# A change to a kernel

A Trainium2 kernel in Tile for eight cores. Each change is traced through the code before it is run; then its result is given, and at the end why.

## The inputs

From the reference program:

~~~python
kernel_name = 'mk_seq_postln_d1_jaxref_r4_80f470'
~~~

The reference program's inputs, by name, type and shape, before any split over the cores:

~~~text
L0_attn_x: bfloat16 [1, 4096, 256]
L0_attn_Wq: bfloat16 [256, 256]
L0_attn_Aq: bfloat16 [256, 8]
L0_attn_Bq: bfloat16 [8, 256]
L0_attn_Wk: bfloat16 [256, 256]
L0_attn_Ak: bfloat16 [256, 8]
L0_attn_Bk: bfloat16 [8, 256]
L0_attn_Wv: bfloat16 [256, 256]
L0_attn_Av: bfloat16 [256, 8]
L0_attn_Bv: bfloat16 [8, 256]
L0_attn_Wp: bfloat16 [256, 256]
L0_ffn_Wg: bfloat16 [256, 8]
L0_ffn_W1: bfloat16 [8, 256, 1024]
L0_ffn_b1: bfloat16 [8, 1024]
L0_ffn_W2: bfloat16 [8, 1024, 256]
L0_ffn_b2: bfloat16 [8, 256]
~~~

## The kernel

This version passes the check below. Parts that the changes do not touch are left out, as marked.

~~~python
import numpy as np
import ml_dtypes
import concourse.bass as bass
import concourse.tile as tile
from concourse import mybir
F32 = mybir.dt.float32
BF16 = mybir.dt.bfloat16
U32 = mybir.dt.uint32
ALU = mybir.AluOpType
ACT = mybir.ActivationFunctionType
AX = mybir.AxisListType
ENG = mybir.EngineType
GROUP = [list(range(8))]
T, D, H, E, HID = 4096, 256, 16, 8, 1024
CAP = 1076.0
EXTRA = 100
DUM = 256
SLOPES = [2.0 ** (-0.5 * (i + 1)) for i in range(H)]
WIN = [min(32, int(np.ceil(87.4 / s / 128.0))) for s in SLOPES]
def input_shard_spec():
    return {}
class Fill:
    def __init__(self):
        self.items, self.now, self.banks, self.credit = [], 0, 0, 0.0
    def add(self, gen):
        it = [gen, 0]
        self.items.append(it)
        return it
    def step(self, budget, nbank):
        self.now += 1
        self.banks = 0
        self.credit = min(self.credit + budget, 1500)
        while self.credit > 0 and self.banks < nbank:
            it = next((i for i in self.items if i[1] <= self.now), None)
            if it is None:
                return
            self.credit -= self.pull(it)
    def pull(self, it):
        try:
            r = next(it[0])
        except StopIteration:
            self.items.remove(it)
            return 0
        if r < 0:
            it[1] = self.now - r
            return 0
        return r
    def drain(self, it):
        while it in self.items:
            self.pull(it)
    def drain_all(self):
        while self.items:
            self.drain(self.items[0])
def kernel(tc, ins, outs):
    nc = tc.nc
    bf = ml_dtypes.bfloat16
    pid = nc.partition_id()
    x, out = ins["L0_attn_x"], outs[0]
    p = np.arange(128)[:, None]
    t16 = np.arange(16)[None, :]
    mc_np = np.zeros((8, 128, 24), np.float32)
    for c in range(8):
        mc_np[c, :, :16] = (8 * t16 + c >= p)
        mc_np[c, :, 16:16 + c] = 1.0
    c_mc = nc.inline_tensor(mc_np.astype(bf), name="c_mc")
    j = (np.arange(32)[None, :] * 128 + np.arange(128)[:, None]).astype(np.float64)
    w_np = np.exp(-j[:, :, None] * np.array(SLOPES)[None, None, :])
    w_np = np.where(w_np < 1.2e-38, 0.0, w_np).astype(np.float32).reshape(128, 512)
    cb_np = np.zeros((128, 528), np.float32)
    for g in range(8):
        cb_np[16 * g:16 * g + 16, 520 + g] = 1.0
    cb_np[:, 392:520] = np.arange(128)[None]
    cb_np[:, 0:128] = np.eye(128)
    cb_np[:, 128:256] = (np.arange(128)[:, None] < np.arange(128)[None, :])
    cb_np[:, 256:384] = 1.0
    for a in range(4):
        cb_np[:, 384 + a] = ((np.arange(128) % 64) // 16 == a)
    c_b = nc.inline_tensor(cb_np.astype(bf), name="c_b")
    c_w = nc.inline_tensor(w_np.astype(bf), name="c_w")
    sel_np = np.zeros((128, 1024), np.float32)
    sel_np[0:8] = np.kron(np.eye(8), np.ones((1, 128)))
    c_sel = nc.inline_tensor(sel_np.astype(bf), name="c_sel")
    cf_np = np.zeros((128, 136), np.float32)
    cf_np[:, 0:128] = np.eye(128)
    cf_np[:, 128:136] = np.arange(8)[None]
    c_f = nc.inline_tensor(cf_np, name="c_f")
    from contextlib import ExitStack
    with ExitStack() as outer, ExitStack() as es:
        sb = lambda name, bufs=1: es.enter_context(tc.sbuf_pool(name=name, bufs=bufs))
        cst = outer.enter_context(tc.sbuf_pool(name="cst", bufs=1))
        big = sb("big")
        xin = sb("xin", 1)
        wk = sb("wk", 2)
        ppool = sb("ppool", 3)
        pb = sb("pb", 2)
        one = sb("one", 1)
        pS = es.enter_context(tc.psum_pool(name="pS", bufs=2))
        pO = es.enter_context(tc.psum_pool(name="pO", bufs=1))
        pM = es.enter_context(tc.psum_pool(name="pM", bufs=2))
        es.enter_context(tc.manual_schedule(engines={ENG.PE, ENG.Activation}))
        fill = Fill()
        wide = {"on": False, "half": None, "n": 0}
        def mm(dt=F32):
            fill.banks += 1
            if wide["on"] and dt == F32:
                wide["n"] += 1
                if wide["n"] % 3:
                    if wide["half"] is None:
                        wide["half"] = pS.tile([128, 2, 512], F32, name="S")
                        h = wide["half"][:, 0, :]
                    else:
                        h = wide["half"][:, 1, :]
                        wide["half"] = None
                    return h
            return pM.tile([128, 512], dt, name="mm")
        def ctile(shape, dt, name):
            return cst.tile(shape, dt, name=name)
        pdiag = [big.tile([128, 2, 4, 128], BF16, name="pd%d" % i) for i in range(8)]
        cb = ctile([128, 528], BF16, "cb")
        nc.sync.dma_start(out=cb[:], in_=c_b[:, :])
        iota128 = cb[:, 392:520]
        identb, ustrict, ones_b, bdm = cb[:, 0:128], cb[:, 128:256], cb[:, 256:384], cb[:, 384:388]
        xl = ctile([128, 4, 256], BF16, "xl")
        xq = x[0].rearrange("(q t c) d -> c t q d", t=128, c=8)
        xv = x[0].rearrange("(m k p) d -> m p k d", p=128, k=8)
        xp = [None] * 4
        hpt = big.tile([128, 4, 8, 256], BF16, name="hp")
        hp = [hpt[:, i] for i in range(4)]
        dw = big.tile([128, 8, 128], BF16, name="dw")
        yy = big.tile([128, 8, 256], BF16, name="yy")
        xTs = [yy[:, 4 * i:4 * i + 4, :].rearrange("p (k a) n -> p k (a n)", k=2) for i in range(2)]
        xTs.append(dw[:].rearrange("p (k a) n -> p k (a n)", k=2))
        wnat = {n: hpt[:, 0, 2 * i:2 * i + 2, :] for i, n in enumerate("qkvp")}
        xlT = hpt[:, 1, 0:4, :].rearrange("p (k a) n -> p k (a n)", k=2)
        anat = ctile([128, 2, 3, 8], BF16, "anat")
        bnat = ctile([8, 3, 256], BF16, "bnat")
        def load_w(eng, n):
            eng.dma_start(out=wnat[n], in_=ins["L0_attn_W" + n][:, :].rearrange("(k p) i -> p k i", p=128))
        def load_ab(eng, i):
            with nc.allow_non_contiguous_dma(reason="small lora factors"):
                eng.dma_start(out=anat[:, :, i, :], in_=ins["L0_attn_A" + "qkv"[i]][:, :].rearrange("(k p) r -> p k r", p=128))
                eng.dma_start(out=bnat[:, i, :], in_=ins["L0_attn_B" + "qkv"[i]][:, :])
        def load_piece(m, halves=1):
            xp[m] = xin.tile([128, 8, 256], BF16, name="xp")
            n = 8 // halves
            for h in range(halves):
                nc.sync.dma_start(out=xp[m][:, h * n:(h + 1) * n], in_=xv[m][:, h * n:(h + 1) * n])
        for i in range(8):
            nc.gpsimd.memset(pdiag[i][:], 0.0)
        load_w(nc.sync, "k")
        load_ab(nc.scalar, 1)
        load_ab(nc.scalar, 0)
        xp[0] = xin.tile([128, 8, 256], BF16, name="xp")
        nc.sync.dma_start(out=xp[0][:, 0:4], in_=xv[0][:, 0:4])
        load_w(nc.sync, "q")
        nc.sync.dma_start(out=xl[:], in_=xq[bass.ds(pid, 1)].rearrange("o t q d -> (o t) q d"))
        load_ab(nc.scalar, 2)
        load_w(nc.sync, "v")
        wtab = ctile([128, 8, 16], BF16, "wtab")
        nc.scalar.dma_start(out=wtab[:], in_=c_w[:, 0:128].rearrange("p (k h) -> p k h", h=16))
        nc.sync.dma_start(out=xp[0][:, 4:8], in_=xv[0][:, 4:8])
        mc = ctile([128, 24], BF16, "mc")
        nc.gpsimd.dma_start(out=mc[:], in_=c_mc[bass.ds(pid, 1)].rearrange("o p t -> (o p) t"))
        mask, cless = mc[:, 0:16], mc[:, 16:24]
        xg = big.tile([128, 8, 2, 128], BF16, name="xg")
        xk = xg[:, 0:4].rearrange("p e k n -> p e (k n)")
        xo = x[0].rearrange("(m k p) d -> k p m d", p=128, k=8)
        nc.sync.dma_start(out=xk, in_=xo[bass.ds(pid, 1)].rearrange("o p m d -> (o p) m d"))
        wo = ctile([128, 3, 16], BF16, "wo")
        with nc.allow_non_contiguous_dma(reason="small"):
            nc.scalar.dma_start(out=wo[:], in_=c_w[:, :].rearrange("p (m k h) -> k p m h", k=8, h=16)[bass.ds(pid, 1)].rearrange("o p m h -> (o p) m h")[:, 1:4, :])
        load_w(nc.sync, "p")
        cf = ctile([128, 136], F32, "cf")
        nc.sync.dma_start(out=cf[:], in_=c_f[:, :])
        ident, iota8 = cf[:, 0:128], cf[:, 128:136]
        wg = ctile([128, 2, 8], BF16, "wg")
        b1n = ctile([128, 1024], BF16, "b1n")
        nc.gpsimd.memset(b1n[:], 0.0)
        sel = ctile([128, 8, 128], BF16, "sel")
        nc.sync.dma_start(out=sel[:], in_=c_sel[:, :].rearrange("p (e n) -> p e n", e=8))
        b2n = ctile([8, 256], BF16, "b2n")
        with nc.allow_non_contiguous_dma(reason="small"):
            nc.sync.dma_start(out=wg[:], in_=ins["L0_ffn_Wg"][:, :].rearrange("(k p) e -> p k e", p=128))
        nc.sync.dma_start(out=b1n[0:8, :], in_=ins["L0_ffn_b1"][:, :])
        nc.sync.dma_start(out=b2n[:], in_=ins["L0_ffn_b2"][:, :])
        w1 = cst.tile([128, 8, 2, 1024], BF16, name="w1")
        w2 = cst.tile([128, 8, 8, 256], BF16, name="w2")
        def load_ffn():
            for e in range(0, 8, 2):
                nc.sync.dma_start(out=w1[:, e:e + 2], in_=ins["L0_ffn_W1"][e:e + 2].rearrange("e (k p) h -> p e k h", p=128))
            for e in range(0, 8, 2):
                nc.sync.dma_start(out=w2[:, e:e + 2], in_=ins["L0_ffn_W2"][e:e + 2].rearrange("e (c p) d -> p e c d", p=128))
        wgf = ctile([128, 2, 8], F32, "wgf")
        eps = ctile([128, 1], F32, "eps")
        nc.vector.memset(eps[:], -0.5)
        econ = ctile([128, 1], F32, "econ")
        nc.vector.memset(econ[:], float(np.e))
        warm = ctile([128, 1], F32, "warm")
        nc.scalar.activation(out=warm[:], in_=eps[:], func=ACT.Exp)
        KT = [big.tile([128, 1024], BF16, name="KT%d" % s) for s in range(2)]
        V = big.tile([128, 8, 288], BF16, name="V")
        kvs = big.tile([128, 3, 544], BF16, name="kvs")
        kva = [big.tile([128, 8, 544], BF16, name="kva%d" % m) for m in range(3)]
        nc.gpsimd.memset(V[:, :, 272:288], 0.0)
        nc.gpsimd.memset(kvs[:, :, 528:544], 0.0)
        def K_of(s, g, kt):
            if kt < 8:
                return KT[s][64 * g:64 * g + 64, kt * 128:(kt + 1) * 128]
            return kva[kt // 8 - 1][64 * g:64 * g + 64, kt % 8, s * 128:(s + 1) * 128]
        def V_of(u, kt, h):
            if kt < 8:
                return V[64 * u:64 * u + 64, kt, 17 * h:17 * h + 32]
            return kva[kt // 8 - 1][64 * u:64 * u + 64, kt % 8, 256 + 17 * h:288 + 17 * h]
        Qbd = [big.tile([128, 4, 4, 128], BF16, name="Qbd%d" % s) for s in range(2)]
        aT = ctile([8, 3, 256], BF16, "aT")
        wT = {n: ctile([128, 2, 256], BF16, "wT" + n) for n in "qkvp"}
        def prep_a(i):
            ps = mm()
            for k in range(2):
                nc.tensor.matmul(ps[0:8, k * 128:(k + 1) * 128], lhsT=anat[:, k, i, :], rhs=identb, start=True, stop=True)
            nc.vector.tensor_scalar(out=aT[:, i, :], in0=ps[0:8, 0:256], scalar1=2.0, scalar2=None, op0=ALU.mult)
        def prep_w(n):
            i = "qkvp".index(n)
            ps = mm()
            for ki in range(2):
                for ko in range(2):
                    o = ps[:, ki * 256 + ko * 128: ki * 256 + (ko + 1) * 128]
                    nc.tensor.matmul(o, lhsT=wnat[n][:, ko, ki * 128:(ki + 1) * 128], rhs=identb, start=True, stop=(n == "p"), skip_group_check=True)
                    if n != "p":
                        nc.tensor.matmul(o, lhsT=bnat[:, i, ki * 128:(ki + 1) * 128], rhs=aT[:, i, ko * 128:(ko + 1) * 128], start=False, stop=True, skip_group_check=True)
            if n in "qk":
                for ki in range(2):
                    nc.vector.tensor_copy(
                        wT[n][:, ki, :].rearrange("p (s g a d) -> p s g a d", s=2, g=2, a=4),
                        ps[:, ki * 256:(ki + 1) * 256].rearrange("p (s a g d) -> p s g a d", s=2, g=2, a=4))
            else:
                nc.vector.tensor_copy(wT[n][:], ps[:].rearrange("p (k o) -> p k o", k=2))
        def tr4(dst, srcs):
            nn = len(srcs)
            for k in range(2):
                ps = mm(BF16)
                for n in range(nn):
                    nc.tensor.transpose(ps[:, n * 128:(n + 1) * 128], srcs[n][:, k * 128:(k + 1) * 128], identb)
                nc.vector.tensor_copy(dst[:, k, 0:nn * 128], ps[:, 0:nn * 128])
                yield 270
# ... lines 246 to 249 left out
        oh_t = big.tile([128, 8, 128], BF16, name="oh_t")
        ct_t = big.tile([128, 8, 128], BF16, name="ct_t")
        sqs = [t[:].rearrange("p (s a) n -> p s (a n)", s=2) for t in (oh_t, ct_t)]
        def norms():
            for i in range(2):
                for s in range(2):
                    ps = mm()
                    nc.tensor.matmul(ps[0:8, :], lhsT=cb[:, 520:528], rhs=sqs[i][:, s, :], start=True, stop=True)
                    nc.vector.tensor_reduce(out=stt[0:8, 2 * i + s:2 * i + s + 1], in_=ps[0:8, :], op=ALU.max, axis=AX.X)
                    yield 270
        def q_heads(q0, nq):
            for s in range(2):
                ps = mm()
                for k in range(2):
                    nc.tensor.matmul(ps[:, 0:nq * 128], lhsT=wT["q"][:, k, s * 128:(s + 1) * 128], rhs=xlT[:, k, q0 * 128:(q0 + nq) * 128], start=(k == 0), stop=(k == 1))
                nc.scalar.activation(out=sqs[0][:, s, q0 * 128:(q0 + nq) * 128], in_=ps[:, 0:nq * 128], func=ACT.Square)
                for q in range(nq):
                    nc.vector.tensor_tensor(
                        out=Qbd[s][:, q0 + q], in0=ps[:, q * 128:(q + 1) * 128].unsqueeze(1).to_broadcast([128, 4, 128]),
                        in1=bdm.unsqueeze(2).to_broadcast([128, 4, 128]), op=ALU.mult)
                yield 530
# ... lines 271 to 316 left out
        kdone = {}
        def attention_groups(qt):
            groups = []
            nd = [[], []]
            for g in range(2):
                for kt in range(8 * qt):
                    for s in range(2):
                        for a in range(4):
                            if kt < WIN[8 * s + 2 * a + g]:
                                nd[g].append((s, kt, a))
            n = max(len(nd[0]), len(nd[1]))
            for i in range(0, n, 4):
                groups.append((None, [nd[0][i:i + 4], nd[1][i:i + 4]]))
            for s, r in [(s, 4 * hf + r) for hf in range(2) for s in range(2) for r in range(4)]:
                    kt = 8 * qt + r
                    a0 = [a for a in range(4) if kt < WIN[8 * s + 2 * a + 1]]
                    if a0:
                        groups.append((r, [[(s, kt, a) for a in a0], [(s, kt, a) for a in a0]]))
            total = sum(len(b) for _, bl in groups for b in bl)
            st = {"started": [False, False], "done": 0, "total": total, "O": None, "qt": qt}
            return [(st, r, bl, i == len(groups) - 1) for i, (r, bl) in enumerate(groups)]
        def do_qk(st, r, bl, last):
            qt = st["qt"]
            for b in bl:
                for (s, kt, a) in b:
                    f = proj.get(kt // 4)
                    while f is not None and f in fill.items and kdone.get(kt // 4, 0) < 2:
                        fill.pull(f)
            if qt:
                fill.drain(proj["own"])
                fill.drain(proj["q"])
            S = pS.tile([128, 2, 512], F32, name="S")
            wd = 128 if r is None else 128 - 16 * r
# ... lines 350 to 352 left out
            while i[0] < len(bl[0]) or i[1] < len(bl[1]):
                for g in range(2):
# ... lines 355 to 360 left out
                    nc.tensor.matmul(S[:, g, i[g] * wd:e * wd].rearrange("p (n w) -> p n w", w=wd),
                                     lhsT=K_of(s, g, kt),
                                     rhs=Qbd[s][64 * g:64 * g + 64, qt, a:a + e - i[g], c0:128], start=True, stop=True, skip_group_check=True)
                    i[g] = e
            return S
        def do_exp(S, st, r, bl, last):
            wd = 128 if r is None else 128 - 16 * r
            c0 = 128 - wd
            if r is None:
                P = ppool.tile([128, 2, 4, 128], BF16, name="P")
            else:
                P = pdiag[r]
# ... lines 373 to 385 left out
        def do_av(P, st, r, bl, last):
            for b in bl:
                for (s, kt, a) in b:
                    f = proj.get(kt // 4)
                    if f is not None and f in fill.items:
                        fill.drain(f)
            if st["O"] is None:
                st["O"] = [pO.tile([128, 512], F32, name="O%d" % u) for u in range(2)]
            for g in range(2):
                for i, (s, kt, a) in enumerate(bl[g]):
                    h = 8 * s + 2 * a + g
                    st["done"] += 1
                    for u in range(2):
                        nc.tensor.matmul(st["O"][u][:, h * 32:(h + 1) * 32], lhsT=P[64 * u:64 * u + 64, g, i, :], rhs=V_of(u, kt, h),
                                         start=not st["started"][u], stop=(st["done"] == st["total"]), skip_group_check=True)
                        st["started"][u] = True
        def layernorm(src, dst):
            st = wk.tile([128, 6], F32, name="st")
            nc.vector.bn_stats(out=st[:], in_=src)
            mv = wk.tile([128, 2], F32, name="mv")
            nc.vector.bn_aggr(out=mv[:], in_=st[:])
            rs = wk.tile([128, 1], F32, name="rs")
            nc.vector.tensor_scalar(out=rs[:], in0=mv[:, 1:2], scalar1=1e-5, scalar2=None, op0=ALU.add)
            nc.gpsimd.tensor_tensor(out=rs[:], in0=rs[:], in1=eps[:], op=ALU.pow)
            nc.vector.tensor_scalar(out=dst, in0=src, scalar1=mv[:, 0:1], scalar2=rs[:], op0=ALU.subtract, op1=ALU.mult)
# ... lines 411 to 413 left out
        PE, DV, AC = nc.tensor, nc.vector, nc.scalar
        pe_n = [PE.shape_register(e) for e in range(8)]
        dv_n2 = [DV.shape_register(e) for e in range(8)]
        dv_n4 = [DV.shape_register(8 + e) for e in range(8)]
        ac_n8 = [AC.shape_register(8 + e) for e in range(8)]
        yT = big.tile([128, 8, 2, 128], BF16, name="yT")
        nc.gpsimd.memset(yT[:], 0.0)
        def post(qt, O):
            tail = qt == 3
            Ov = [o[:, :].rearrange("p (h d) -> p h d", h=16)[:, :, 0:17] for o in O]
            o0 = one.tile([128, 16, 17], F32, name="o0")
            (nc.scalar.copy if tail else nc.vector.tensor_copy)(o0[:], Ov[0])
            o1 = one.tile([128, 16, 17], F32, name="o1")
            nc.vector.tensor_tensor(out=o1[:], in0=o0[:], in1=Ov[1], op=ALU.add)
            rl = wk.tile([128, 16], F32, name="rl")
            nc.vector.reciprocal(rl[:], o1[:, :, 16])
            nc.vector.tensor_reduce(out=rm[:, qt:qt + 1], in_=rl[:], op=ALU.max, axis=AX.X)
            on = one.tile([128, 16, 16], BF16, name="on")
            nc.vector.tensor_tensor(out=on[:], in0=o1[:, :, 0:16], in1=rl[:].unsqueeze(2).to_broadcast([128, 16, 16]), op=ALU.mult)
            yield -3
            oT = one.tile([128, 2, 128], BF16, name="oT")
# ... lines 435 to 443 left out
            r1 = one.tile([128, 256], F32, name="r1")
            nc.vector.tensor_tensor(out=r1[:], in0=ps[:, 0:256], in1=xl[:, qt, :], op=ALU.add)
            yield 270
            yield -2
# ... lines 448 to 450 left out
            r1T = one.tile([128, 2, 128], F32, name="r1T")
            nc.vector.tensor_copy(r1T[:], ps[:, 0:256].rearrange("p (k t) -> p k t", k=2))
            st = wk.tile([128, 6], F32, name="st")
            nc.vector.bn_stats(out=st[:], in_=r1[:])
            mv = wk.tile([128, 2], F32, name="mv")
            nc.vector.bn_aggr(out=mv[:], in_=st[:])
            rs = wk.tile([128, 1], F32, name="rs")
            nc.vector.tensor_scalar(out=rs[:], in0=mv[:, 1:2], scalar1=1e-5, scalar2=None, op0=ALU.add)
# ... lines 459 to 464 left out
            lg = wk.tile([128, 8], F32, name="lg")
            nc.vector.tensor_copy(lg[:], ps[:, 0:8])
            v8 = wk.tile([128, 8], F32, name="v8")
            i8 = wk.tile([128, 8], U32, name="i8")
            nc.vector.max(out=v8[:], in_=lg[:])
            nc.vector.max_index(out=i8[:], in_max=v8[:], in_values=lg[:])
            i8f = wk.tile([128, 2], F32, name="i8f")
            nc.vector.tensor_copy(i8f[:], i8[:, 0:2])
            oh = wk.tile([128, 2, 8], F32, name="oh")
            for k in range(2):
                nc.vector.tensor_scalar(out=oh[:, k, :], in0=iota8, scalar1=i8f[:, k:k + 1], scalar2=None, op0=ALU.is_equal)
            pay = wk.tile([128, 16], BF16, name="pay")
# ... lines 477 to 483 left out
            allp = wk.tile([128, 8, nw], BF16, name="allp%d" % nw)
# ... lines 485 to 489 left out
            x1b = pb.tile([128, 256], BF16, name="x1b")
# ... lines 491 to 493 left out
            def decide():
                mx = wk.tile([128, 5], F32, name="mx")
# ... lines 496 to 501 left out
                sc = wk.tile([1, 8], F32, name="sc")
# ... lines 503 to 513 left out
            def finish(acc):
                ob = one.tile([128, 256], BF16, name="ob")
                layernorm(acc[:], ob[:])
                ob8 = wk.tile([128, 8, 256], BF16, name="ob8")
                with tc.collective(replica_groups=GROUP, shared_outs=[ob8[:]], sems=1) as cc:
                    (recv,) = cc.sems
                    cc.remote_dma_broadcast_einops(ob8[:], ob[:], remote_sem=recv, repeat="R p f -> S p R f")
                    cc.wait_inc(recv, 16, acquire=[ob8[:]])
                nc.sync.dma_start(out=out[0].rearrange("(q t c) d -> q t c d", t=128, c=8)[qt], in_=ob8[:])
            def capacity():
                sq = wk.tile([128, 8], BF16, name="sq")
                with nc.allow_low_precision(reason="counts up to 8 are exact"):
                    nc.vector.tensor_reduce(out=sq[:], in_=allh.rearrange("p c e -> p e c"), op=ALU.add, axis=AX.X)
                if qt == 0:
                    nc.vector.tensor_copy(srun[:, 0], sq[:])
                elif qt < 3:
                    nc.vector.tensor_tensor(out=srun[:, qt], in0=srun[:, qt - 1], in1=sq[:], op=ALU.add)
                cm = wk.tile([128, 8, 8], F32, name="cm")
                nc.vector.tensor_tensor(out=cm[:], in0=allh, in1=cless.unsqueeze(2).to_broadcast([128, 8, 8]), op=ALU.mult)
                own = wk.tile([128, 8], F32, name="own")
                nc.vector.tensor_reduce(out=own[:], in_=cm[:].rearrange("p c e -> p e c"), op=ALU.add, axis=AX.X)
                ps = mm()
                nc.tensor.matmul(ps[:, 0:8], lhsT=ustrict, rhs=sq[:], start=True, stop=(qt == 0))
                if qt:
                    nc.tensor.matmul(ps[:, 0:8], lhsT=ones_b, rhs=srun[:, qt - 1], start=False, stop=True)
                nc.vector.tensor_tensor(out=own[:], in0=ps[:, 0:8], in1=own[:], op=ALU.add)
                nc.vector.scalar_tensor_tensor(out=wf_ref[0][:], in0=own[:], scalar=CAP, in1=wf_ref[0][:], op0=ALU.is_lt, op1=ALU.mult)
            wf_ref = [None]
            def gates():
                df = wk.tile([128, 1], F32, name="df")
                nc.vector.tensor_scalar(out=df[:], in0=v8[:, 1:2], scalar1=v8[:, 0:1], scalar2=rs[:], op0=ALU.subtract, op1=ALU.mult)
                nc.gpsimd.tensor_tensor(out=df[:], in0=econ[:], in1=df[:], op=ALU.pow)
                gt = wk.tile([128, 2], F32, name="gt")
# ... lines 547 to 549 left out
                wf = wk.tile([128, 8], F32, name="wf")
                nc.vector.tensor_scalar(out=wf[:], in0=oh[:, 0, :], scalar1=gt[:, 0:1], scalar2=None, op0=ALU.mult)
                nc.vector.scalar_tensor_tensor(out=wf[:], in0=oh[:, 1, :], scalar=gt[:, 1:2], in1=wf[:], op0=ALU.mult, op1=ALU.add)
                x1 = pb.tile([128, 256], F32, name="x1")
# ... lines 554 to 556 left out
            if tail:
                wf, x1 = gates()
                hpd = hpt[:].rearrange("p a c n -> p (a c n)").rearrange("p (e c n) -> p e c n", e=8, c=8)
                x1T = one.tile([128, 2, 128], BF16, name="x1T")
# ... lines 561 to 564 left out
                acc = one.tile([128, 256], F32, name="acc")
                def up_all(e):
                    for c4 in range(2):
                        ps = mm()
                        for cc in range(4):
                            c = 4 * c4 + cc
                            for k in range(2):
                                nc.tensor.matmul(ps[:, cc * 128:(cc + 1) * 128], lhsT=w1[:, e, k, c * 128:(c + 1) * 128], rhs=x1T[:, k, :], start=(k == 0), stop=(k == 1), skip_group_check=True)
                        nc.vector.tensor_tensor(out=hpd[:, e, 4 * c4:4 * c4 + 4, :], in0=ps[:, :].rearrange("p (c t) -> p c t", c=4),
                                                in1=b1T[:, e * 8 + 4 * c4:e * 8 + 4 * c4 + 4].unsqueeze(2).to_broadcast([128, 4, 128]), op=ALU.add)
                    nc.scalar.activation(out=hpd[:, e], in_=hpd[:, e], func=ACT.Gelu_apprx_tanh)
                for e in range(11):
                    if e < 8:
                        up_all(e)
                    if e == 2:
# ... lines 580 to 582 left out
                        wfT = wk.tile([8, 128], BF16, name="wfT")
# ... lines 584 to 600 left out
            ci = wk.tile([1, 8], mybir.dt.int32, name="ci")
            nc.vector.tensor_scalar(out=ci[:], in0=ps[0:1, 8:16], scalar1=1.0, scalar2=128.0, op0=ALU.max, op1=ALU.min)
            rk = wk.tile([128, 8], F32, name="rk")
            nc.vector.scalar_tensor_tensor(out=rk[:], in0=ps[:, 0:8], scalar=1.0, in1=ohs, op0=ALU.add, op1=ALU.mult)
            rkb = wk.tile([128, 8], BF16, name="rkb")
# ... lines 606 to 610 left out
            why = "the counts are clamped to 1..128 just above"
            _, nv = nc.values_load_multi_w_load_instructions(ci[0:1, 0:8], engines=(ENG.PE, ENG.DVE, ENG.Activation), min_val=1, max_val=128,
                                                             skip_runtime_bounds_check_because=why)
            for q in range(0, 8, 4):
                sl = slice(q, q + 4)
                PE.move_shape(pe_n[sl], [((1, n),) for n in nv[sl]])
                DV.move_shape(dv_n2[sl], [((1, n), (128, 2)) for n in nv[sl]])
                DV.move_shape(dv_n4[sl], [((1, n), (128, 4)) for n in nv[sl]])
# ... lines 619 to 621 left out
            def gather(e0):
                ps = mm()
                psv = ps[:, :].rearrange("p (e k n) -> p e k n", e=2, k=2)
                for e in (e0, e0 + 1):
                    for k in range(2):
                        nc.tensor.matmul(psv[:, e - e0, k, :].shape_from_register(pe_n[e]), lhsT=x1b[:, k * 128:(k + 1) * 128],
                                         rhs=oh_t[:, e, :].shape_from_register(pe_n[e]), start=True, stop=True, skip_group_check=True)
                for e in (e0, e0 + 1):
                    nc.vector.tensor_copy(xg[:, e].shape_from_register(dv_n2[e]), psv[:, e - e0].shape_from_register(dv_n2[e]))
            def up(e):
                for c4 in range(2):
                    ps = mm()
                    psv = ps[:, :].rearrange("p (c n) -> p c n", c=4)
                    for cc in range(4):
                        c = 4 * c4 + cc
                        o = psv[:, cc, :].shape_from_register(pe_n[e])
                        nc.tensor.matmul(o, lhsT=b1n[:, c * 128:(c + 1) * 128], rhs=sel[:, e, :].shape_from_register(pe_n[e]), start=True, stop=False, skip_group_check=True)
                        for k in range(2):
                            nc.tensor.matmul(o, lhsT=w1[:, e, k, c * 128:(c + 1) * 128],
                                             rhs=xg[:, e, k, :].shape_from_register(pe_n[e]), start=False, stop=(k == 1), skip_group_check=True)
                    h = hpv[:, e, 4 * c4:4 * c4 + 4, :]
                    nc.vector.tensor_copy(h.shape_from_register(dv_n4[e]), psv.shape_from_register(dv_n4[e]))
                    yield 350
            def down(e0):
                ps = mm()
                psv = ps[:, :].rearrange("p (e k n) -> p e k n", e=2, k=2)
                for e in (e0, e0 + 1):
                    for db in range(2):
                        for c in range(8):
                            nc.tensor.matmul(psv[:, e - e0, db, :].shape_from_register(pe_n[e]), lhsT=w2[:, e, c, db * 128:(db + 1) * 128],
                                             rhs=hpv[:, e, c, :].shape_from_register(pe_n[e]), start=(c == 0), stop=(c == 7), skip_group_check=True)
                    yield 480
                for e in (e0, e0 + 1):
                    nc.vector.tensor_copy(yT[:, e].shape_from_register(dv_n2[e]), psv[:, e - e0].shape_from_register(dv_n2[e]))
            def turn(e0):
                ps = mm()
                for e in (e0, e0 + 1):
                    for db in range(2):
                        o = (e - e0) * 256 + db * 128
                        nc.tensor.matmul(ps[:, o:o + 128], lhsT=yT[:, e, db, :], rhs=identb, start=True, stop=True, skip_group_check=True)
                nc.vector.tensor_copy(yy[:, e0:e0 + 2, :], ps[:, :].rearrange("p (e d) -> p e d", e=2))
            def weights():
                capacity()
                nc.vector.tensor_tensor(out=dw[:], in0=identb.unsqueeze(1).to_broadcast([128, 8, 128]), in1=wf[:].unsqueeze(2).to_broadcast([128, 8, 128]), op=ALU.mult)
                yield 60
                yield -2
                ps = mm()
                nc.tensor.transpose(ps[0:8, 0:128], wf[:], ident)
                nc.vector.tensor_copy(wfT[:], ps[0:8, 0:128])
                for h in range(2):
                    ps = mm()
                    for q in range(4):
                        e = 4 * h + q
                        nc.tensor.matmul(ps[:, q * 128:(q + 1) * 128], lhsT=oh_t[:, e, :], rhs=dw[:, e, :], start=True, stop=True, skip_group_check=True)
                    nc.vector.tensor_copy(ct_t[:, 4 * h:4 * h + 4, :], ps[:, :].rearrange("p (e t) -> p e t", e=4))
                    yield 270
            wfT = wk.tile([8, 128], BF16, name="wfT")
            gather(0)
            yield 120
            for e in range(8):
                if e % 2 == 0 and e < 6:
                    gather(e + 2)
                    yield 120
                yield from up(e)
            yield -1
            for e in range(8):
                nc.scalar.activation(out=hpv[:, e].shape_from_register(ac_n8[e]), in_=hpv[:, e].shape_from_register(ac_n8[e]), func=ACT.Gelu_apprx_tanh)
            yield -1
            yield from weights()
            for e in range(0, 8, 2):
                yield from down(e)
                if e:
                    turn(e - 2)
                    yield 260
            yield -1
            turn(6)
            yield 260
            yield -1
            ps = mm()
            nc.tensor.matmul(ps[:, 0:256], lhsT=wfT[:], rhs=b2n[:], start=True, stop=False, skip_group_check=True)
            for e in range(8):
                nc.tensor.matmul(ps[:, 0:256], lhsT=ct_t[:, e, :], rhs=yy[:, e, :], start=False, stop=(e == 7), skip_group_check=True)
            acc = one.tile([128, 256], F32, name="acc")
            nc.vector.tensor_tensor(out=acc[:], in0=ps[:, 0:256], in1=x1[:], op=ALU.add)
            finish(acc)
            yield 1200
        wide["on"] = True
        p0 = project(0, 0)
        prep_a(1)
        prep_a(0)
        next(p0), next(p0)
        prep_w("k")
        prep_w("q")
        for k in range(2):
            ps = mm(BF16)
            nc.tensor.transpose(ps[:, 0:128], xl[:, 0, k * 128:(k + 1) * 128], identb)
            nc.vector.tensor_copy(xlT[:, k, 0:128], ps[:, 0:128])
        next(p0), next(p0)
        for _ in q_heads(0, 1):
            pass
        wide["on"] = False
        wide["half"] = None
        def v_first():
            prep_a(2)
            prep_w("v")
            yield 800
            yield from p0
        def q_rest():
            for k in range(2):
                ps = mm(BF16)
                for q in range(1, 4):
                    nc.tensor.transpose(ps[:, q * 128:(q + 1) * 128], xl[:, q, k * 128:(k + 1) * 128], identb)
                nc.vector.tensor_copy(xlT[:, k, 128:512], ps[:, 128:512])
                yield 200
            yield from q_heads(1, 3)
        proj[0] = fill.add(v_first())
        nc.gpsimd.tensor_copy(V[:, :, 0:272].rearrange("p k (h d) -> p k h d", d=17)[:, :, :, 16], wtab[:])
        nc.gpsimd.tensor_copy(kvs[:, :, 256:528].rearrange("p m (h d) -> p m h d", d=17)[:, :, :, 16], wo[:])
        def late_prep():
            nc.vector.tensor_copy(wgf[:], wg[:])
            prep_w("p")
            ps = mm()
            for c in range(8):
                nc.tensor.matmul(ps[:, c * 8:(c + 1) * 8], lhsT=b1n[:, c * 128:(c + 1) * 128], rhs=identb[:, 0:8], start=True, stop=True, skip_group_check=True)
            nc.vector.tensor_copy(b1T[:].rearrange("p (e c) -> p c e", e=8), ps[:, 0:64].rearrange("p (c e) -> p c e", c=8))
            ps = mm()
            for k in range(2):
                nc.tensor.matmul(ps[:, 0:8], lhsT=ones_b, rhs=wg[:, k, :], start=(k == 0), stop=(k == 1))
            for k in range(2):
                nc.vector.scalar_tensor_tensor(out=wgf[:, k, :], in0=ps[:, 0:8], scalar=-1.0 / 256, in1=wgf[:, k, :], op0=ALU.mult, op1=ALU.add)
            yield 600
        load_ffn()
        fill.add(late_prep())
        def chain(*gens):
            for g in gens:
                yield from g
        proj["own"] = fill.add(own_tiles())
        proj[1] = fill.add(project(0, 1))
        proj["q"] = fill.add(chain(q_rest(), norms()))
        def boundary(st):
            qt = st["qt"]
            if qt == 3:
                wide["on"] = True
            fill.add(post(qt, st["O"]))
        G = [g for qt in range(4) for g in attention_groups(qt)]
        S = {}
        for i in range(2):
            S[i] = do_qk(*G[i])
        for i in range(len(G)):
            P = do_exp(S.pop(i), *G[i])
            if i + 2 < len(G):
                S[i + 2] = do_qk(*G[i + 2])
            if i:
                do_av(Pprev, *G[i - 1])
                if G[i - 1][3]:
                    boundary(G[i - 1][0])
            Pprev = P
            r, bl = G[i][1], G[i][2]
            cols = max(len(bl[0]), len(bl[1])) * (128 if r is None else 128 - 16 * r)
            blocks = len(bl[0]) + len(bl[1])
            fill.step(180 + 1.67 * cols - 0.55 * cols - 30 * blocks + EXTRA, 2 if cols >= 256 else 1)
        do_av(Pprev, *G[-1])
        boundary(G[-1][0])
        fill.drain_all()
        es.close()
        bad = nc.values_load(flag[0:1, 0:1], min_val=0, max_val=1, skip_runtime_bounds_check_because="a comparison result, 0 or 1")
        with tc.If(bad != 0):
            safe_path(tc, nc, x, out, wT, cb, cf, wgf, b1T, b2n, w1, w2, eps, econ)
def safe_path(tc, nc, x, out, wT, cb, cf, wgf, b1T, b2n, w1, w2, eps, econ):
    identb, ustrict, ones_b = cb[:, 0:128], cb[:, 128:256], cb[:, 256:384]
    ident, iota8 = cf[:, 0:128], cf[:, 128:136]
    from contextlib import ExitStack
    with ExitStack() as es:
        sp = es.enter_context(tc.sbuf_pool(name="safe", bufs=1))
        pp = es.enter_context(tc.psum_pool(name="safep", bufs=1))
        KT = [sp.tile([128, 4096], BF16, name="sKT%d" % s) for s in range(2)]
        V = sp.tile([128, 32, 256], BF16, name="sV")
        dif = sp.tile([128, 4096], F32, name="sdif")
        sc = sp.tile([128, 4096], F32, name="ssc")
        P = sp.tile([128, 4096], BF16, name="sP")
        run = sp.tile([128, 8], F32, name="srun2")
        base = sp.tile([128, 1], F32, name="sbase")
        nc.vector.memset(run[:], 0.0)
        nc.gpsimd.iota(dif[:], pattern=[[-1, 4096]], base=0, channel_multiplier=1, allow_small_or_imprecise_dtypes=True)
        def t2(src, dt, idt, name):
            dst = sp.tile([128, 2, 128], dt, name=name)
            ps = pp.tile([128, 256], dt, name="tp" + ("b" if dt == BF16 else "f"))
            for k in range(2):
                nc.tensor.transpose(ps[:, k * 128:(k + 1) * 128], src[:, k * 128:(k + 1) * 128], idt)
            nc.vector.tensor_copy(dst[:], ps[:].rearrange("p (k t) -> p k t", k=2))
            return dst
        for i in range(32):
            xt = sp.tile([128, 256], BF16, name="sxt")
            nc.sync.dma_start(out=xt[:], in_=x[0][i * 128:(i + 1) * 128, :])
            xT = t2(xt, BF16, identb, "sxT")
            for s in range(2):
                ps = pp.tile([128, 512], F32, name="pa")
                for k in range(2):
                    nc.tensor.matmul(ps[:, 0:128], lhsT=wT["k"][:, k, s * 128:(s + 1) * 128], rhs=xT[:, k, :], start=(k == 0), stop=(k == 1))
                nc.vector.tensor_copy(KT[s][:, i * 128:(i + 1) * 128], ps[:, 0:128])
            ps = pp.tile([128, 512], F32, name="pa")
            for k in range(2):
                nc.tensor.matmul(ps[:, 0:256], lhsT=xT[:, k, :], rhs=wT["v"][:, k, :], start=(k == 0), stop=(k == 1))
            nc.vector.tensor_copy(V[:, i, :], ps[:, 0:256])
        with tc.For_i(0, 32, 1) as i:
            xt = sp.tile([128, 256], BF16, name="sx2")
            nc.sync.dma_start(out=xt[:], in_=x[0].rearrange("(t p) d -> t p d", p=128)[bass.ds(i, 1)].rearrange("o p d -> (o p) d"))
            xT = t2(xt, BF16, identb, "sxT2")
            Q = sp.tile([128, 2, 4, 128], BF16, name="sQ")
            for s in range(2):
                ps = pp.tile([128, 512], F32, name="pa")
                for k in range(2):
                    nc.tensor.matmul(ps[:, 0:128], lhsT=wT["q"][:, k, s * 128:(s + 1) * 128], rhs=xT[:, k, :], start=(k == 0), stop=(k == 1))
                nc.vector.tensor_tensor(out=Q[:, s], in0=ps[:, 0:128].unsqueeze(1).to_broadcast([128, 4, 128]),
                                        in1=cb[:, 384:388].unsqueeze(2).to_broadcast([128, 4, 128]), op=ALU.mult)
            on = sp.tile([128, 256], BF16, name="son")
            for h in range(H):
                s, a, g = h // 8, (h % 8) // 2, h % 2
                tmp = sp.tile([128, 512], F32, name="stmp")
                for b in range(8):
                    ks = slice(b * 512, (b + 1) * 512)
                    ps = pp.tile([128, 512], F32, name="pa")
                    nc.tensor.matmul(ps[:], lhsT=Q[64 * g:64 * g + 64, s, a, :], rhs=KT[s][64 * g:64 * g + 64, ks], start=True, stop=True)
                    nc.vector.tensor_scalar(out=tmp[:], in0=dif[:, ks], scalar1=0.0, scalar2=-1e30, op0=ALU.is_lt, op1=ALU.mult)
                    nc.vector.scalar_tensor_tensor(out=tmp[:], in0=dif[:, ks], scalar=SLOPES[h], in1=tmp[:], op0=ALU.mult, op1=ALU.add)
                    nc.vector.scalar_tensor_tensor(out=sc[:, ks], in0=ps[:], scalar=0.25, in1=tmp[:], op0=ALU.mult, op1=ALU.add)
                m = sp.tile([128, 1], F32, name="sm")
                nc.vector.tensor_reduce(out=m[:], in_=sc[:], op=ALU.max, axis=AX.X)
                nc.vector.tensor_scalar(out=m[:], in0=m[:], scalar1=-1.0, scalar2=None, op0=ALU.mult)
                l = sp.tile([128, 1], F32, name="sl")
                nc.scalar.activation(out=P[:], in_=sc[:], func=ACT.Exp, bias=m[:], scale=1.0, accum_out=l[:])
                nc.vector.reciprocal(l[:], l[:])
                po = pp.tile([128, 16], F32, name="po")
                for b in range(8):
                    pt = pp.tile([128, 512], BF16, name="pt")
                    for q in range(4):
                        nc.tensor.transpose(pt[:, q * 128:(q + 1) * 128], P[:, (4 * b + q) * 128:(4 * b + q + 1) * 128], identb)
                    PT = sp.tile([128, 512], BF16, name="sPT")
                    nc.vector.tensor_copy(PT[:], pt[:])
                    for q in range(4):
                        kt = 4 * b + q
                        nc.tensor.matmul(po[:], lhsT=PT[:, q * 128:(q + 1) * 128], rhs=V[:, kt, h * 16:(h + 1) * 16], start=(kt == 0), stop=(kt == 31))
                nc.vector.tensor_scalar(out=on[:, h * 16:(h + 1) * 16], in0=po[:], scalar1=l[:], scalar2=None, op0=ALU.mult)
            nc.vector.tensor_scalar(out=dif[:], in0=dif[:], scalar1=128.0, scalar2=None, op0=ALU.add)
            def ln(src, dst):
                st = sp.tile([128, 6], F32, name="sst")
                nc.vector.bn_stats(out=st[:], in_=src)
                mv = sp.tile([128, 2], F32, name="smv")
                nc.vector.bn_aggr(out=mv[:], in_=st[:])
                rs = sp.tile([128, 1], F32, name="srs")
                nc.vector.tensor_scalar(out=rs[:], in0=mv[:, 1:2], scalar1=1e-5, scalar2=None, op0=ALU.add)
                nc.gpsimd.tensor_tensor(out=rs[:], in0=rs[:], in1=eps[:], op=ALU.pow)
                nc.vector.tensor_scalar(out=dst, in0=src, scalar1=mv[:, 0:1], scalar2=rs[:], op0=ALU.subtract, op1=ALU.mult)
            oT = t2(on, BF16, identb, "soT")
            ps = pp.tile([128, 512], F32, name="pa")
            for k in range(2):
                nc.tensor.matmul(ps[:, 0:256], lhsT=oT[:, k, :], rhs=wT["p"][:, k, :], start=(k == 0), stop=(k == 1))
            r1 = sp.tile([128, 256], F32, name="sr1")
            nc.vector.tensor_tensor(out=r1[:], in0=ps[:, 0:256], in1=xt[:], op=ALU.add)
            x1 = sp.tile([128, 256], F32, name="sx1")
            ln(r1[:], x1[:])
            x1Tf = t2(x1, F32, ident, "sx1Tf")
            x1T = sp.tile([128, 2, 128], BF16, name="sx1T")
            nc.vector.tensor_copy(x1T[:], x1Tf[:])
            ps = pp.tile([128, 512], F32, name="pa")
            for k in range(2):
                nc.tensor.matmul(ps[:, 0:8], lhsT=x1Tf[:, k, :], rhs=wgf[:, k, :], start=(k == 0), stop=(k == 1))
            lg = sp.tile([128, 8], F32, name="slg")
            nc.vector.tensor_copy(lg[:], ps[:, 0:8])
            v8 = sp.tile([128, 8], F32, name="sv8")
            i8 = sp.tile([128, 8], U32, name="si8")
            nc.vector.max(out=v8[:], in_=lg[:])
            nc.vector.max_index(out=i8[:], in_max=v8[:], in_values=lg[:])
            i8f = sp.tile([128, 2], F32, name="si8f")
            nc.vector.tensor_copy(i8f[:], i8[:, 0:2])
            oh = sp.tile([128, 2, 8], F32, name="soh")
            for k in range(2):
                nc.vector.tensor_scalar(out=oh[:, k, :], in0=iota8, scalar1=i8f[:, k:k + 1], scalar2=None, op0=ALU.is_equal)
            ohs = sp.tile([128, 8], BF16, name="sohs")
            nc.vector.tensor_tensor(out=ohs[:], in0=oh[:, 0, :], in1=oh[:, 1, :], op=ALU.add)
            df = sp.tile([128, 1], F32, name="sdf")
            nc.vector.tensor_tensor(out=df[:], in0=v8[:, 1:2], in1=v8[:, 0:1], op=ALU.subtract)
            nc.gpsimd.tensor_tensor(out=df[:], in0=econ[:], in1=df[:], op=ALU.pow)
            gt = sp.tile([128, 2], F32, name="sgt")
# ... lines 906 to 908 left out
            wf = sp.tile([128, 8], F32, name="swf")
            nc.vector.tensor_scalar(out=wf[:], in0=oh[:, 0, :], scalar1=gt[:, 0:1], scalar2=None, op0=ALU.mult)
            nc.vector.scalar_tensor_tensor(out=wf[:], in0=oh[:, 1, :], scalar=gt[:, 1:2], in1=wf[:], op0=ALU.mult, op1=ALU.add)
            ps = pp.tile([128, 512], F32, name="pa")
            nc.tensor.matmul(ps[:, 0:8], lhsT=ustrict, rhs=ohs[:], start=True, stop=True, skip_group_check=True)
            nc.tensor.matmul(ps[:, 8:16], lhsT=ones_b, rhs=ohs[:], start=True, stop=True, skip_group_check=True)
            pos = sp.tile([128, 8], F32, name="spos")
# ... lines 916 to 918 left out
            psf = pp.tile([128, 256], F32, name="tpf")
            nc.tensor.transpose(psf[0:8, 0:128], wf[:], ident)
            wfT = sp.tile([8, 128], BF16, name="swfT")
            nc.vector.tensor_copy(wfT[:], psf[0:8, 0:128])
            ps = pp.tile([128, 512], F32, name="pa")
            nc.tensor.matmul(ps[:, 0:256], lhsT=wfT[:], rhs=b2n[:], start=True, stop=True)
            acc = sp.tile([128, 256], F32, name="sacc")
            nc.vector.tensor_tensor(out=acc[:], in0=ps[:, 0:256], in1=x1[:], op=ALU.add)
            for e in range(8):
                hp = sp.tile([128, 8, 128], BF16, name="shp")
                for c4 in range(2):
                    ps = pp.tile([128, 512], F32, name="pa")
# ... lines 931 to 937 left out
                ps = pp.tile([128, 512], F32, name="pa")
# ... lines 939 to 941 left out
            ob = sp.tile([128, 256], BF16, name="sob")
# ... lines 943 to 945 left out
~~~

## The check

Each version is built for the chip and then run in the instruction-level simulator with its race detector on. The run must end, and the outputs must be finite and agree with the reference within bounds. A version can fail by a data race, a semaphore race, a deadlock, NaN or inf, wrong values, a read of memory that it has not written, or a refusal by the build. The simulator fills memory that was never written with NaN and refuses most reads of bytes that still belong to an earlier tile. Tile gives a tile its slot at its first write; tiles of one tag take their slots in the order in which the code first writes them, while other ready work may be reordered; a deadlock over slots is found when the kernel is built.

## Change 1, to the kernel above

~~~diff
--- before.py
+++ after.py
@@ -97,7 +97,7 @@
         pS = es.enter_context(tc.psum_pool(name="pS", bufs=2))
         pO = es.enter_context(tc.psum_pool(name="pO", bufs=1))
         pM = es.enter_context(tc.psum_pool(name="pM", bufs=2))
-        es.enter_context(tc.manual_schedule(engines={ENG.PE, ENG.Activation}))
+        es.enter_context(tc.manual_schedule(engines={ENG.PE, ENG.Activation, ENG.DVE}))
         fill = Fill()
         wide = {"on": False, "half": None, "n": 0}
         def mm(dt=F32):
@@ -762,7 +762,7 @@
             qt = st["qt"]
             if qt == 3:
                 wide["on"] = True
-            fill.add(post(qt, st["O"]))
+            fill.pull(fill.add(post(qt, st["O"])))
         G = [g for qt in range(4) for g in attention_groups(qt)]
         S = {}
         for i in range(2):
~~~

### Trace

1. Hunk one adds `ENG.DVE` to the `manual_schedule` set, so VectorE instructions traced before `es.close()` keep code order. It touches no shape or index. Hunk two changes `boundary`: the `post` generator is pulled once when it is added. That emits its first segment (O0 and O1 in `pO`, tags `o0`, `o1`, `rl`, `on`, the column `rm[:, qt]`) at that point and leaves `it[1] = now + 3`.

2. `add` returns `it`, and `pull(it)` calls `next(it[0])`. The first yield is `yield -3`, so `r < 0`, `it[1] = self.now + 3` and 0 is returned. No `mm()` occurs before that yield, so neither `pM` nor the `wide` halves are touched. The call is legal.

3. Can hunk one lock O? `pO` has `bufs=1`, and `do_av` makes new O tiles when `st["O"] is None`. The new O0 and O1 need the old pair released, which needs `o0[:]` and `o1` to have read it. If `post` first ran from `fill.step`, those reads could be traced after VectorE evacuations that depend on PE work behind the new O matmul. That would be a cycle once VectorE is in code order. Here `boundary(G[i - 1][0])` follows the last `do_av` of the quarter, and the next quarter's `do_av` is in the following trip. Both reads precede the new first write in the code. Hunk two closes exactly this.

4. Trips: qt 0 has no off-diagonal blocks and 2×2×4 = 16 diagonal groups, so G[15] is its last. At i = 16, `do_qk(G[18])` is traced, then `do_av(G[15])`, then `post(0)` segment one; G[16]'s `do_av` comes at i = 17. In qt 1 the lists hold 47 and 51 blocks, giving 13 groups, and kt 8 to 15 add 3 + 8 diagonal ones: 24 groups. The last boundary follows `do_av(Pprev, *G[-1])`, before `drain_all`.

5. Can the early segment of `post(1)` meet an unread single-slot tile of `post(0)`? The `one` tags have one slot. `o0` and `o1` are read only inside segment one. `on` feeds `oT` in segment two, due three steps after boundary 0. 24 steps lie between the boundaries, and `own` and `q` were drained by `do_qk` at qt 1. So `post(0)` is far past `on` by then. Later quarters are longer.

6. `post(0)` may still be in its `down` work at boundary 1: its sixteen `up` yields cost 5600 and eight `down` yields 3840, against about 613 credit per full step. Can `post(1)` now overtake and overwrite `oh_t`, `ct_t` or the shape registers? `post(0)` is earlier in `items` and is chosen whenever ready. Only its two late `yield -1` gaps let `post(1)` in. The first can admit segment two; the second can admit at most the `r1` segment, which ends in `yield -2`. The writes of `oh_t` and `move_shape` come after the payload exchange. The lines there are partly left out, so their yields cannot be counted; nothing printed brings those writes into the gaps.

7. Rotating `wk` tags have two slots and `pb` two. With two posts alive, `wf`, `wfT`, `x1` and `x1b` need two. `rs` is also taken by `layernorm` in `finish`, but `post(0)`'s `rs` was last used in `gates`, before that. No third live holder is visible.

8. `down` keeps its `ps` across two yields of 480 before the copy. An `mm()` by another generator in between would need the other `pM` slot; the PE order was already fixed. The VectorE copy follows its PE writers, so code order adds only edges pointing backwards.

9. Cross-engine waits: `rs` goes VectorE, GpSimd `pow`, VectorE, in code order. Each such `pow` reads only what VectorE wrote earlier in the code, so a VectorE op waiting there does not block what that `pow` needs. On eight cores the same code order holds, so each payload is produced before any VectorE consumer of the exchange. `decide`, `do_exp` and `own_tiles` are partly left out and are not guessed at.

10. For qt 3, `o0` is copied by `nc.scalar.copy`, on an engine already in code order, after the last `do_exp`. `wide["on"]` is set first, yet `pS` is first taken in `drain_all`, when all score tiles have been read. `safe_path` runs after `es.close()`, so its VectorE order is untouched.

11. PSUM bank pairs and data edges still follow from the tile accesses; arithmetic and operands are unchanged. The riskiest access is the first matmul into the reused O pair, closed by `fill.pull(fill.add(post(qt, st["O"])))`. What remains is a slot cycle in unseen lines. The forecast is a pass, with deadlock as the main alternative.

Verdict before the run: it passes the check (chance of passing: 77 in 100).

### Result

The version passed the check.

## Why change 1 passed

A near version deadlocked:

~~~text
concourse.bass_interp.DeadlockException: Deadlock detected!
Tile O0_1647 (needed by I-1649, InstMatmult from kernel.py::399) is waiting for a slot of tag 'O0' (without tag= or offset=, a tile's tag is its name) of pool 'pO' (bufs=1); all of that tag's slots are held by O0_798.
Tile P_1740 (needed by I-1741, InstActivation from kernel.py::376) is waiting for a slot of tag 'P' (without tag= or offset=, a tile's tag is its name) of pool 'ppool' (bufs=3); all of that tag's slots are held by P_1603, P_1640, P_1693.
If the tiles on a line above must be live at the same time, raise bufs= for their tag or give some of them another tag.
[cut]
~~~

From that version to this one:

~~~diff
--- before.py
+++ after.py
@@ -763,5 +763,5 @@
             if qt == 3:
                 wide["on"] = True
-            fill.add(post(qt, st["O"]))
+            fill.pull(fill.add(post(qt, st["O"])))
         G = [g for qt in range(4) for g in attention_groups(qt)]
         S = {}
~~~

The easiest place to break was the reuse of the single-slot O pair. `pO` has `bufs=1`, so the next quarter's first matmuls in `do_av`, into O0 and O1, cannot start until `post` has read the old tile of each, `Ov[0]` into `o0[:]` and `Ov[1]` into `o1[:]`.

Once `ENG.DVE` is in `manual_schedule`, VectorE keeps code order. Those reads must therefore be traced before any VectorE instruction that depends on PE work behind that matmul. `fill.pull(fill.add(post(qt, st["O"])))` traces them at the boundary. For quarter 0 this is in trip 16, and the next `do_av` comes in trip 17.

The near version has plain `fill.add(post(qt, st["O"]))`, which leaves the reads to a later `fill.step`, behind any earlier item in `items` that is ready. Its message says `O0_1647`, needed by `I-1649, InstMatmult`, waits for the slot held by `O0_798`. `P_1740` also waits, with its three slots held. The message does not name the blocked reader, but `st["O"]` is handed only to `post`, and the one line that differs traces its first reads earlier. So the late VectorE read of `O0_798` is the fault. Which VectorE instruction it queued behind is not shown; it must be one that waits on PE work behind I-1649. `do_exp` takes the P tiles that the waiting `do_av` matmuls read, so they are held by I-1649 and the matmuls after it.

In the original kernel VectorE was not in the manual set, so the scheduler could move the ready reads forward. The rule is from the code (`bufs=1`, manual order) and the message.

On a chip. No chip run of this version is shown, and a pass in the simulator leaves that open.

The trace in hindsight. Step 3 decided it: it named the O slot cycle and the line that closes it, and the near version's message bears this out. Recounted: 16 groups in quarter 0; lists of 47 and 51 blocks, hence 13 groups, and 3 + 8 diagonal ones, 24 in all; 5600, 3840 and about 613 credit.

Step 6 rested on a guess about how far `post(0)` had run, and its exchange lines are left out. Its count of two `yield -1` gaps holds only if `post(0)` had reached `down` by boundary 1; between `up` and `down` the code has two more `yield -1` and the `yield -2` in `weights`. Steps 5, 7 and 9 likewise lean on left-out lines. The result settles the doubt about a slot cycle in unseen lines for this build. No second fault was named.

To carry over. When an engine is added to a manual schedule and a generator defers that engine's reads of a single-slot PSUM tile, check that the reads are traced before the next write that takes the slot.
